# A change to a kernel

A Trainium2 kernel in Tile for eight cores. Each change is traced through the code before it is run; then its result is given, and at the end why.

## The inputs

From the reference program:

~~~python
kernel_name = 'mk_xattn_ffn_d1_seqx_r2_9a7529'
~~~

The reference program's inputs, by name, type and shape, before any split over the cores:

~~~text
x: bfloat16 [4, 1024, 512]
ctx_1024: bfloat16 [4, 1024, 512]
L0_ffn_weight: bfloat16 [512, 512]
~~~

## The kernel

This version passes the check below.

~~~python
import ml_dtypes
import numpy as np
import concourse.bass as bass
from concourse import mybir
from concourse.libnrt import logical_to_physical_core_id, get_dma_mask_from_physical, PhysicalAddress
BF = mybir.dt.bfloat16
F32 = mybir.dt.float32
ALU = mybir.AluOpType
ACTF = mybir.ActivationFunctionType
ET = mybir.EngineType
P = 128
D = 512
NJ = 4
OW = 64
LN_EPS = 1e-5
QOFF = 192.0
def input_shard_spec():
    return {
        "x": (("core_a", "core_b"), None, None),
        "ctx_1024": (("core_a", "core_b"), None, None),
        "L0_ffn_weight": (("core_a", "core_b", "hbm"), None),
    }
def _tables():
    h = np.array([[1.0]])
    while h.shape[0] < P:
        h = np.block([[h, h], [h, -h]])
    z = h.copy()
    z[:, 0] = 0.0
    return np.concatenate([z, h, z, -h, h, h, h, -h], 1).astype(ml_dtypes.bfloat16)
class _Chip:
    def __init__(self, arm):
        self.rank = arm.logical % 8
        self.base = arm.logical - self.rank
        self.arm = arm
    def to(self, rank):
        tgt = PhysicalAddress.from_phys(
            logical_to_physical_core_id(self.base + rank, self.arm.node_id_4), node_id=self.arm.node_id_4)
        return tgt, get_dma_mask_from_physical(self.arm.pa.phys, tgt.phys)
    def engines_from(self, rank):
        src = logical_to_physical_core_id(self.base + rank, self.arm.node_id_4)
        return bin(get_dma_mask_from_physical(src, self.arm.pa.phys)).count("1")
ARRIVE = [[(0, 2), (1,), (3,)], [(0,), (2,), (1,), (3,)], [(0,), (2,), (1,), (3,)], [(0,), (2,), (1,), (3,)]]
HALVED = (1, 2)
OWN = (0, 1, 2)
SHARERS = (1, 2, 2, 1)
DVE_KE = ()
DVE_Q = {(0, 0), (0, 1), (1, 0), (2, 0), (3, 0)}
DVE_XE = ()
ROTATE = (0, 1, 2)
ROTATE2 = (1, 2)
ORDER = """
KT0a KE0a LS0a LS0b LQ0 LR0 XQ0 KT0b KE0b LS1a Q0a Q0b KT1a KE1a LQ1 WABS SC0_0 XK1 LR1 XQ1 SM0_0 SC1_0 KT3a WT
SE1_0 Q1a XN1 KT2a KE2a XK2 AT0_0 X10 BF0 WY KE3a WC WS LS2a LQ2 AT1_0 SC1_2 SM1_2 SC2_0 LR2 WTR XK3 WE XT0 XE0
SE2_0 Q2a AT1_2 SC2_4 WX X11 LS3a SQ0 XN2 SD0 SM2_4 HD0 SQ1 SD1 MX0 LQ3 XQ2 QM0 AT2_0 QZ0 AT2_4 SC3_0 SE3_0 BF1 X12
SC3_6 LR3 BG1 XT1 QT0 Q3a SC3_4 RF0 XE1 HD1 BF2 BG2 QE0 FF0 RF1 OS0 SE3_4 XT2 AT3_0 SQ2 SD2 XN3 MX1 QM1 RF2 OUT0
SM3_6 SHIP0 QZ1 QT1 XE2 HD2 QE1 AT3_4 AT3_6 MX2 QM2 QZ2 FF1 XQ3 X13a XT3a XE3a X13b XT3b OS1 OUT1a SHIP1a XE3b OUT1b
QT2 QE2 SHIP1b HD3a HD3b MX3a SQ3 MX3b SD3 RF3 MF3 FF2 QM3 QZ3a QT3a OS2 OUT2a OUT2b QZ3b SHIP2a SHIP2b QE3a QT3b
FF3q FF3p QE3b FF3a OS3 OUT3a SHIP3a FF3b OUT3b SHIP3b
"""
def kernel(tc, ins, outs):
    nc = tc.nc
    x, ctx, w, out = ins["x"], ins["ctx_1024"], ins["L0_ffn_weight"], outs[0]
    h_dram = nc.inline_tensor(_tables(), name="hadamard_table")
    def par(eng):
        return eng.snap(eng.partition_id() % 2)
    with (
        tc.tile_pool(name="const", bufs=1) as const,
        tc.tile_pool(name="psT", bufs=2, space=bass.MemoryType.PSUM) as psT,
        tc.tile_pool(name="psS", bufs=2, space=bass.MemoryType.PSUM) as psS,
        tc.tile_pool(name="psA", bufs=2, space=bass.MemoryType.PSUM) as psA,
        tc.tile_pool(name="psH", bufs=1, space=bass.MemoryType.PSUM) as psH,
        tc.tile_pool(name="psO", bufs=1, space=bass.MemoryType.PSUM) as psO,
    ):
        def buf(name, *shape, dt=BF, p=P):
            return const.tile([p, *shape], dt, name=name)
        J = range(NJ)
        recv = buf("recv", NJ, 8, D)
        eye2 = buf("eye2", 2, 2, P)
        eye = eye2[:, 0, 0, :]
        tri = buf("tri", 2, P)
        mask = buf("mask", 2, P)
        hm = buf("hm", 2, 2, 2, P)
        zero = buf("zero", D)
        w_nat = buf("w_nat", D, p=OW)
        w_mine = buf("w_mine", 4, OW)
        wT = buf("wT", 8, 4, OW)
        KT = buf("KT", 2 * NJ, 4, P)
        Q = buf("Q", 2 * NJ, D)
        xs = [buf(f"xs{j}", 1 if j else 2, D) for j in J]
        ks = [buf(f"ks{j}", 1 if j else 2, D) for j in J]
        xq = [buf(f"xq{j}", D) for j in J]
        scT = [buf(f"scT{j}", 2 * j + 2, P) for j in J]
        x1 = [buf(f"x1{j}", D) for j in J]
        x1T = [buf(f"x1T{j}", 2, 2, P) for j in J]
        y = [buf(f"y{j}", D) for j in J]
        qT = [buf(f"qT{j}", 4, P) for j in J]
        junk = [buf(f"junk{j}", D) for j in J]
        epsc = buf("epsc", 3, dt=F32)
        warm = buf("warm", 1, dt=F32)
        def sm(nm, *shape):
            return [buf(f"{nm}{j}", *shape, dt=F32) for j in J]
        st, mv, rs, rr = sm("st", 2, 6), sm("mv", 2, 2), sm("rs", 2), sm("rr", 3, 2)
        nm, ss, fl, rf, mx, am, qm, osc = (sm(n, 1) for n in ("nm", "ss", "fl", "rf", "mx", "am", "qm", "osc"))
        with tc.collective(replica_groups=[list(range(8))], shared_outs=[recv[:], wT[:], KT[:], Q[:]], sems=6 + sum(len(g) for g in ARRIVE) + len(HALVED)) as cc, \
                tc.manual_schedule(engines={ET.PE, ET.Activation, ET.DVE, ET.Pool, ET.SP}):
            w_sem, sent, p_sems = cc.sems[0], cc.sems[1], cc.sems[2:6]
            out_sems, n = [], 6
            for j in J:
                out_sems.append({b: cc.sems[n + i] for i, g in enumerate(ARRIVE[j]) for b in g})
                n += len(ARRIVE[j])
            upper_sems = dict(zip(HALVED, cc.sems[n:]))
            def rows(t, j):
                return t[0, 256 * j:256 * j + 256, :].rearrange("(i q) d -> i q d", q=2)
            nc.vector.memset(zero[:], 0.0)
            def WU(n):
                pz = psS.tile([P, D], F32, name="ps")
                for _ in range(n):
                    nc.tensor.matmul(pz[:], zero[:, 0:P], zero[:], start=True, stop=True)
            WU(4)
            p_pe = par(nc.tensor)
            WU(1)
            nc.vector.memset(epsc[:, 0:1], LN_EPS)
            nc.vector.memset(epsc[:, 1:2], LN_EPS * D * 1e-10)
            nc.vector.memset(warm[:], 1.0)
            nc.scalar.activation(warm[:], warm[:], ACTF.Sqrt)
            for q in range(2):
                for t, src in ((xs, x), (ks, ctx)):
                    nc.sync.dma_start(out=t[0][:, q, :], in_=rows(src, 0)[:, q, :])
            p_act, p_sp = par(nc.scalar), par(nc.sync)
            for eng, p, load in ((nc.scalar, p_act, ((ks, ctx, 1), (xs, x, 1))),
                                 (nc.sync, p_sp, ((ks, ctx, 2), (xs, x, 2), (ks, ctx, 3), (xs, x, 3)))):
                for t, src, j in load:
                    eng.dma_start(out=t[j][:], in_=rows(src, j)[:, bass.ds(p, 1), :])
                    if eng is nc.scalar and t is xs:
                        eng.dma_start(out=w_nat[:], in_=w[:, :])
            nc.sync.dma_start(out=hm[:], in_=h_dram[:, :].rearrange("p (a b c f) -> p a b c f", a=2, b=2, c=2))
            nc.gpsimd.memset(eye2[:], 1.0)
            nc.gpsimd.memset(eye2[:, 1, 1, :], -1.0)
            nc.gpsimd.affine_select(eye2[:], eye2[:], [[0, 4], [1, P]], ALU.is_equal, 0.0, base=0, channel_multiplier=-1)
            nc.gpsimd.memset(tri[:], 1.0)
            nc.gpsimd.affine_select(tri[:], tri[:], [[1, 2], [1, P]], ALU.is_gt, 0.0, base=0, channel_multiplier=-1)
            p_pool = par(nc.gpsimd)
            own_pool = bass.ds(p_pool, 1)
            nc.gpsimd.tensor_copy(mask[:, 0, :], tri[:, 1, :])
            nc.gpsimd.tensor_copy(mask[:, 1:2, :], tri[:, own_pool, :])
            live, got = {}, {}
            u1 = {j: buf(f"u{j}", D) for j in ROTATE}
            u2 = {j: buf(f"v{j}", D) for j in ROTATE2}
            mx2 = buf("mx2", 2, dt=F32)
            ws = buf("ws", 4, dt=F32, p=OW)
            wabs, wa, wb, wq = (buf(n, D, p=OW) for n in ("wabs", "wa", "wb", "wq"))
            def WABS():
                nc.scalar.activation(wabs[:], w_nat[:], ACTF.Abs, accum_out=ws[:, 0:1])
            def WT():
                v = nc.vector
                v.tensor_scalar(ws[:, 0:1], ws[:, 0:1], 1.0 / D, 1e-5, ALU.mult, ALU.max)
                v.reciprocal(ws[:, 1:2], ws[:, 0:1])
                v.tensor_scalar(ws[:, 2:3], ws[:, 0:1], 1.0 / 7.0, None, ALU.mult)
                v.tensor_scalar(ws[:, 3:4], ws[:, 0:1], -QOFF / 7.0, None, ALU.mult)
            def WY():
                nc.scalar.activation(wa[:], w_nat[:], ACTF.Copy, bias=QOFF, scale=ws[:, 1:2])
            def WC():
                nc.vector.tensor_scalar(wb[:], wa[:], QOFF + 1.0, QOFF - 1.0, ALU.min, ALU.max)
            def WS():
                nc.scalar.activation(wq[:], wb[:], ACTF.Identity, bias=ws[:, 3:4], scale=ws[:, 2:3])
            def WTR():
                live["w"] = pw = psT.tile([P, 4, OW], BF, name="pT")
                for c in range(4):
                    nc.tensor.transpose(pw[:, c, :], wq[:, c * P:(c + 1) * P], eye[0:OW, 0:OW])
            def WE():
                nc.scalar.copy(w_mine[:], live["w"][:])
            def WX():
                for arm in tc.SwitchCoreId([ET.Pool], n=256):
                    chip = _Chip(arm)
                    free, sends = 0xFFFF, []
                    for r in sorted(range(8), key=lambda r: bin(chip.to(r)[1]).count("1")):
                        tgt, m = chip.to(r)
                        mine = [e for e in range(16) if (m & free) >> e & 1][:2]
                        assert len(mine) == 2
                        em = sum(1 << e for e in mine)
                        free &= ~em
                        sends.append(bass.RemoteDMATransfer(
                            dma_engine_mask=em, srcs=[w_mine[:]],
                            dsts=[bass.Dst(wT[:, chip.rank, :, :], rid=tgt.rid, pnc=tgt.pnc, write_sem=w_sem.sem)]))
                    cc.remote_dma_fused(sends, local_sem=sent)
                cc.wait_inc(w_sem, 16, acquire=[wT[:]])
            def KTt(j, q):
                live["kt", j, q] = pk = psT.tile([P, 4, P], BF, name="pT")
                for c in range(4):
                    nc.tensor.transpose(pk[:, c, :], ks[j][:, q, c * P:(c + 1) * P], eye)
            def KE(j, q):
                pk = live["kt", j, q]
                if (j, q) in DVE_KE:
                    nc.vector.tensor_copy(KT[:, 2 * j + q, :, :], pk[:])
                else:
                    nc.scalar.copy(KT[:, 2 * j + q, :, :], pk[:])
            def mine(j):
                return 1 if j else 2
            def sibling(t, j, sem, also=()):
                for arm in tc.SwitchCoreId([ET.Pool], n=256):
                    chip = _Chip(arm)
                    tgt, m = chip.to(chip.rank ^ 1)
                    assert bin(m).count("1") == chip.engines_from(chip.rank ^ 1) == 16
                    cc.remote_dma(t[:, 2 * j + 1], t[:, 2 * j], remote_sem=p_sems[sem], local_sem=sent,
                                  pid=tgt.pnc, routing_id=tgt.rid, dma_engine_mask=m)
                got.setdefault(sem, []).append(t[:, 2 * j + 1])
                if len(got[sem]) == SHARERS[sem]:
                    cc.wait_inc(p_sems[sem], 16 * len(got[sem]), acquire=got[sem])
            def XK(j):
                sibling(KT, j, j - 1)
            def XN(j):
                sibling(Q, j, j)
            def LS(j, q):
                nc.vector.bn_stats(st[j][:, q, :], xs[j][:, q, :])
                nc.vector.bn_aggr(mv[j][:, q, :], st[j][:, q, :])
            def LQ(j):
                nc.scalar.activation(rs[j][:, 0:mine(j)], mv[j][:, 0:mine(j), 1], ACTF.Sqrt, bias=epsc[:, 0:1])
            def LR(j):
                v = slice(0, mine(j))
                nc.vector.reciprocal(rr[j][:, 0, v], rs[j][:, v])
                nc.vector.scalar_tensor_tensor(rr[j][:, 1, v], mv[j][:, v, 0], -1.0, rr[j][:, 0, v], ALU.mult, ALU.mult)
            def QA(j, q):
                e = nc.vector if (j, q) in DVE_Q else nc.gpsimd
                e.tensor_scalar(Q[:, 2 * j + q, :], xs[j][:, q, :], rr[j][:, 0, q:q + 1], rr[j][:, 1, q:q + 1],
                                ALU.mult, ALU.add)
            def XQ(j):
                v, own = slice(0, mine(j)), slice(0, 1) if j else own_pool
                nc.gpsimd.tensor_scalar(rr[j][:, 2, v], rr[j][:, 0, v], 1.0, None, ALU.add)
                nc.gpsimd.tensor_scalar(xq[j][:].rearrange("p (o d) -> p o d", o=1), xs[j][:, own, :],
                                        rr[j][:, 2, own], rr[j][:, 1, own], ALU.mult, ALU.add)
                nc.gpsimd.tensor_scalar(nm[j][:], mv[j][:, own, 0], -1.0, None, ALU.mult)
            def group(j, g):
                return 2 if j < 2 or g >= 4 else 4
            def block(j, i):
                return (0, 1, 2, 4, 3, 5, 6, 7)[i] if j == 3 else i
            def SC(j, g):
                m = group(j, g)
                live["s", j, g] = ps = psS.tile([P, m, P], F32, name="ps")
                for k in range(m):
                    for c in range(4):
                        rhs = KT[:, 2 * j, c, :] if j else KT[:, 0:2, c, :][:, bass.ds(p_pe, 1), :]
                        nc.tensor.matmul(ps[:, k, :], KT[:, block(j, g + k), c, :], rhs, start=(c == 0), stop=(c == 3))
            def SE(j, g):
                m = group(j, g)
                nc.scalar.copy(scT[j][:, g:g + m, :], live["s", j, g][:])
            def SM(j, g):
                nc.vector.tensor_tensor(scT[j][:, g:g + 2, :], live["s", j, g][:], mask[:], ALU.mult)
            def AT(j, g):
                nb = 2 * j + 2
                if g == 0:
                    live["a", j] = psA.tile([P, D], F32, name="pa")
                for b in range(g, g + group(j, g)):
                    nc.tensor.matmul(live["a", j][:], scT[j][:, b, :], Q[:, block(j, b), :], start=(b == 0), stop=(b == nb - 1))
            def X1(j):
                nc.vector.tensor_tensor(x1[j][:], live["a", j][:], xq[j][:], ALU.add)
            def SQ(j):
                nc.scalar.activation(junk[j][:], x1[j][:], ACTF.Square, bias=nm[j][:], accum_out=ss[j][:])
            def SD(j):
                nc.scalar.activation(fl[j][:], ss[j][:], ACTF.Sqrt, bias=epsc[:, 1:2], scale=1e-10)
            def butterfly(dst, src, dim):
                v = [t[:].rearrange("p (a c f) -> p a c f", a=2, c=2) for t in (dst, src)]
                sel = (lambda t, i: t[:, i, :, :]) if dim == 0 else (lambda t, i: t[:, :, i, :])
                for i, op in enumerate((ALU.add, ALU.subtract)):
                    nc.gpsimd.tensor_tensor(sel(v[0], i), sel(v[1], 0), sel(v[1], 1), op)
            def BFLY(j):
                butterfly(u1[j], x1[j], 0)
            def BFLY2(j):
                butterfly(u2[j], u1[j], 1)
            def XT(j):
                if j in u1:
                    u = u2.get(j, u1[j])
                    live["xt", j] = pt = psT.tile([P, 2, 2, P], BF, name="pT")
                    for b in range(2):
                        for a in range(2):
                            c = 2 * a + b
                            nc.tensor.transpose(pt[:, b, a, :], u[:, c * P:(c + 1) * P], eye)
                    return
                live["xt", j] = pt = psT.tile([P, 2, 2, P], F32, name="pT")
                for b in range(2):
                    for a in range(2):
                        c = 2 * a + b
                        nc.tensor.matmul(pt[:, b, :, :], x1[j][:, c * P:(c + 1) * P], eye2[:, a, :, :],
                                         start=(a == 0), stop=(a == 1))
            def XE(j):
                nc.scalar.copy(x1T[j][:], live["xt", j][:])
            def HD(j):
                live["h", j] = ph = psH.tile([P, 2, 2, P], F32, name="ph")
                for a in range(2):
                    for b in range(2):
                        if j in u2:
                            nc.tensor.matmul(ph[:, a, b, :], x1T[j][:, b, a, :], hm[:, a, b if a else 0, b if not a else 0, :],
                                             start=True, stop=True)
                            continue
                        nc.tensor.matmul(ph[:, a, :, :], x1T[j][:, b, a, :], hm[:, a, b, :, :],
                                         start=(b == 0), stop=(b == 1))
            def MX(j):
                nc.vector.tensor_reduce(mx[j][:], live["h", j][:].rearrange("p a c f -> p (a c f)"),
                                        mybir.AxisListType.X, ALU.max, apply_absolute_value=True)
            def QM(j):
                nc.vector.tensor_scalar(am[j][:], mx[j][:], fl[j][:], 1.0 / 7.0, ALU.max, ALU.mult)
                nc.vector.reciprocal(qm[j][:], am[j][:])
            def RF(j):
                nc.vector.reciprocal(rf[j][:], fl[j][:])
            def QZ(j):
                nc.scalar.activation(y[j][:], live["h", j][:].rearrange("p a c f -> p (a c f)"), ACTF.Copy,
                                     bias=QOFF, scale=qm[j][:])
            def OS(j):
                nc.gpsimd.tensor_scalar(osc[j][:], am[j][:], rf[j][:], 7.0 * 1e-5, ALU.mult, ALU.mult)
            def QT(j):
                live["qt", j] = py = psT.tile([P, 4, P], BF, name="pT")
                for c in range(4):
                    nc.tensor.transpose(py[:, c, :], y[j][:, c * P:(c + 1) * P], eye)
            def QE(j):
                nc.vector.tensor_scalar(qT[j][:], live["qt", j][:], -QOFF, 7.0, ALU.add, ALU.min)
            def FF(j, lo, hi):
                live["o", j, lo] = po = psO.tile([P, hi - lo, OW], F32, name="po")
                for c in range(4):
                    nc.tensor.matmul(po[:], qT[j][:, c, :], wT[:, lo:hi, c, :], start=(c == 0), stop=(c == 3))
            def FFh(part):
                lo = 0 if part in "pa" else 4
                if part in "pq":
                    live["o", 3, lo] = (psS if lo else psO).tile([P, 4, OW], F32, name="ps" if lo else "po")
                for c in (0, 1) if part in "pq" else (2, 3):
                    nc.tensor.matmul(live["o", 3, lo][:], qT[3][:, c, :], wT[:, lo:lo + 4, c, :],
                                     start=(c == 0), stop=(c == 3))
            def X1h(j, b):
                v = lambda t: t.rearrange("p (a c f) -> p a c f", a=2, c=2)[:, :, b, :]
                nc.vector.tensor_tensor(v(x1[j][:]), v(live["a", j][:]), v(xq[j][:]), ALU.add)
            def XTh(j, b):
                live["xt", j, b] = pt = psT.tile([P, 2, P], F32, name="pT")
                for a in range(2):
                    c = 2 * a + b
                    nc.tensor.matmul(pt[:], x1[j][:, c * P:(c + 1) * P], eye2[:, a, :, :], start=(a == 0), stop=(a == 1))
            def XEh(j, b):
                if b in DVE_XE:
                    nc.vector.tensor_copy(x1T[j][:, b, :, :], live["xt", j, b][:])
                else:
                    nc.scalar.copy(x1T[j][:, b, :, :], live["xt", j, b][:])
            def HDh(j, a):
                live["h", j, a] = ph = (psH, psS)[a].tile([P, 2, P], F32, name=("ph", "ps")[a])
                for b in range(2):
                    nc.tensor.matmul(ph[:], x1T[j][:, b, a, :], hm[:, a, b, :, :], start=(b == 0), stop=(b == 1))
            def MXh(j, a):
                nc.vector.tensor_reduce(mx2[:, a:a + 1], live["h", j, a][:].rearrange("p c f -> p (c f)"),
                                        mybir.AxisListType.X, ALU.max, apply_absolute_value=True)
            def MF3():
                nc.vector.tensor_scalar(mx[3][:], mx2[:, 0:1], fl[3][:], 1.0 / 7.0, ALU.max, ALU.mult)
            def QM3():
                nc.vector.tensor_scalar(am[3][:], mx2[:, 1:2], 1.0 / 7.0, mx[3][:], ALU.mult, ALU.max)
                nc.vector.reciprocal(qm[3][:], am[3][:])
            def QZh(j, a):
                ph = live["h", j, a][:].rearrange("p c f -> p (c f)")
                yh = y[j][:, 256 * a:256 * a + 256]
                if a:
                    nc.vector.tensor_scalar(yh, ph, qm[j][:], QOFF, ALU.mult, ALU.add)
                else:
                    nc.scalar.activation(yh, ph, ACTF.Copy, bias=QOFF, scale=qm[j][:])
            def QTh(j, a):
                live["qt", j, a] = py = psT.tile([P, 2, P], BF, name="pT")
                for c in range(2):
                    nc.tensor.transpose(py[:, c, :], y[j][:, (2 * a + c) * P:(2 * a + c + 1) * P], eye)
            def QEh(j, a):
                nc.vector.tensor_scalar(qT[j][:, 2 * a:2 * a + 2, :], live["qt", j, a][:], -QOFF, 7.0, ALU.add, ALU.min)
            def OUT(j, lo, hi):
                po = (live["o", j, lo][:] if j == 3 else live["o", j, 0][:, lo:hi, :]).rearrange("p r e -> p (r e)")
                s = slice(lo * OW, hi * OW)
                nc.vector.scalar_tensor_tensor(recv[:, j, 0, s], po, osc[j][:], x1[j][:, s], ALU.mult, ALU.add)
            own_slots = [w_mine[:]] + [t[:, 2 * j] for t in (KT, Q) for j in J[1:]]
            def SHIP(j, lo, hi):
                s = slice(lo * OW, hi * OW)
                for arm in tc.SwitchCoreId([ET.Pool], n=256):
                    chip = _Chip(arm)
                    if chip.rank == 0:
                        if j == 3 and lo:
                            cc.wait_inc(sent, 7 * 16, acquire_for_writing=own_slots, block_collective=True)
                        continue
                    tgt, m = chip.to(0)
                    second = j in HALVED and chip.rank == 5
                    cc.remote_dma(recv[:, j, chip.rank, s], recv[:, j, 0, s],
                                  remote_sem=upper_sems[j] if second else out_sems[j][chip.rank // 2], local_sem=sent,
                                  pid=tgt.pnc, routing_id=tgt.rid, dma_engine_mask=m)
                    if j == 3 and lo:
                        cc.wait_inc(sent, 7 * 16 + 7 * bin(m).count("1"), block_collective=True,
                                    acquire_for_writing=[recv[:, :, 0, :], *own_slots])
            def STORE():
                for arm in tc.SwitchCoreId([ET.Pool, ET.SP], n=256):
                    chip = _Chip(arm)
                    if chip.rank:
                        continue
                    inc = [chip.engines_from(r) if r else 0 for r in range(8)]
                    for j in J:
                        oj = out[:, 256 * j:256 * j + 256, :].rearrange("b (i q) d -> i b q d", q=2)
                        rj = recv[:, j, :, :].rearrange("p (b q) d -> p b q d", q=2)
                        if j in OWN:
                            nc.sync.dma_start(out=oj[:, 0, 0, :], in_=rj[:, 0, 0, :])
                        for g in ARRIVE[j]:
                            if j in HALVED and g == (2,):
                                for q in range(2):
                                    cc.wait_inc(upper_sems[j] if q else out_sems[j][2], 2 * inc[4 + q],
                                                acquire=[recv[:, j, 4 + q, :]])
                                    nc.sync.dma_start(out=oj[:, 2, q, :], in_=rj[:, 2, q, :])
                                continue
                            cc.wait_inc(out_sems[j][g[0]],
                                        (2 if j else 1) * sum(inc[2 * b] + inc[2 * b + 1] for b in g),
                                        acquire=[recv[:, j, max(1, 2 * b):2 * b + 2, :] for b in g])
                            for b in g:
                                q = slice(1, 2) if j in OWN and b == 0 else slice(0, 2)
                                nc.sync.dma_start(out=oj[:, b, q, :], in_=rj[:, b, q, :])
            q_of = {"a": 0, "b": 1}
            half = {"": (0, 8), "a": (0, 4), "b": (4, 8)}
            per_j = {"BF": BFLY, "BG": BFLY2, "LQ": LQ, "LR": LR, "XK": XK, "XN": XN, "XQ": XQ, "X1": X1, "SQ": SQ, "SD": SD, "XT": XT, "XE": XE, "HD": HD,
                     "MX": MX, "QM": QM, "RF": RF, "QZ": QZ, "OS": OS, "QT": QT, "QE": QE}
            per_q = {"KT": KTt, "KE": KE, "LS": LS, "Q": QA}
            per_g = {"SC": SC, "SE": SE, "SM": SM, "AT": AT}
            per_half = {"FF": FF, "OUT": OUT, "SHIP": SHIP}
            halves = {"X1": X1h, "XT": XTh, "XE": XEh, "HD": HDh, "MX": MXh, "QZ": QZh, "QT": QTh, "QE": QEh}
            last = {"MF": MF3, "QM": QM3}
            once = {"WABS": WABS, "WT": WT, "WY": WY, "WC": WC, "WS": WS, "WTR": WTR, "WE": WE, "WX": WX}
            for step in ORDER.split():
                if step[:2] == "WU":
                    WU(int(step[2:]))
                    continue
                if step in once:
                    once[step]()
                    continue
                k = next(i for i, c in enumerate(step) if c.isdigit() and not (step[:2] == "X1" and i == 1))
                op, j, rest = step[:k], int(step[k]), step[k + 1:]
                if step[:3] == "FF3":
                    FFh(rest)
                elif j == 3 and op in halves and rest:
                    halves[op](j, q_of[rest])
                elif j == 3 and op in last:
                    last[op]()
                elif op in per_j:
                    per_j[op](j)
                elif op in per_q:
                    per_q[op](j, q_of[rest])
                elif op in per_g:
                    per_g[op](j, int(rest[1:]))
                else:
                    per_half[op](j, *half[rest])
            STORE()
~~~

## The check

Each version is built for the chip and then run in the instruction-level simulator with its race detector on. The run must end, and the outputs must be finite and agree with the reference within bounds. A version can fail by a data race, a semaphore race, a deadlock, NaN or inf, wrong values, a read of memory that it has not written, or a refusal by the build. The simulator fills memory that was never written with NaN and refuses most reads of bytes that still belong to an earlier tile. Tile gives a tile its slot at its first write; tiles of one tag take their slots in the order in which the code first writes them, while other ready work may be reordered; a deadlock over slots is found when the kernel is built. The race detector takes semaphore waits and drains, with what follows from them, as order. Queue order serves between TensorE's matmuls and transposes, except in the row-tile case below; on another engine it does not order a compute instruction's write after an earlier compute instruction's read, whatever the distance. It also counts as data races, when nothing orders them, two engines on one PSUM bank and 32-partition quadrant, reads included; two matmuls from different row tiles of one tiling mode into one bank and quadrant; and two Pool instructions in which different Q7 cores both read or both write the same 16 partitions, the cores being counted from each operand's start partition. A wait on an engine's compute instruction covers its earlier compute instructions. Most reads of SBUF or PSUM bytes last written under another tensor's name are refused, padding included.

## Change 1, to the kernel above

~~~diff
--- before.py
+++ after.py
@@ -101,13 +101,15 @@
             return [buf(f"{nm}{j}", *shape, dt=F32) for j in J]
         st, mv, rs, rr = sm("st", 2, 6), sm("mv", 2, 2), sm("rs", 2), sm("rr", 3, 2)
         nm, ss, fl, rf, mx, am, qm, osc = (sm(n, 1) for n in ("nm", "ss", "fl", "rf", "mx", "am", "qm", "osc"))
-        with tc.collective(replica_groups=[list(range(8))], shared_outs=[recv[:], wT[:], KT[:], Q[:]], sems=6 + sum(len(g) for g in ARRIVE) + len(HALVED)) as cc, \
+        with tc.collective(replica_groups=[list(range(8))], shared_outs=[recv[:], wT[:], KT[:], Q[:]], sems=5 + sum(len(g) for g in ARRIVE) + len(HALVED)) as cc, \
                 tc.manual_schedule(engines={ET.PE, ET.Activation, ET.DVE, ET.Pool, ET.SP}):
             w_sem, sent, p_sems = cc.sems[0], cc.sems[1], cc.sems[2:6]
             out_sems, n = [], 6
             for j in J:
-                out_sems.append({b: cc.sems[n + i] for i, g in enumerate(ARRIVE[j]) for b in g})
-                n += len(ARRIVE[j])
+                gs = ARRIVE[j] if j else ARRIVE[j][:-1]
+                out_sems.append({b: cc.sems[n + i] for i, g in enumerate(gs) for b in g})
+                n += len(gs)
+            out_sems[0].update({b: p_sems[0] for b in ARRIVE[0][-1]})
             upper_sems = dict(zip(HALVED, cc.sems[n:]))
             def rows(t, j):
                 return t[0, 256 * j:256 * j + 256, :].rearrange("(i q) d -> i q d", q=2)
@@ -401,7 +403,8 @@
                                     nc.sync.dma_start(out=oj[:, 2, q, :], in_=rj[:, 2, q, :])
                                 continue
                             cc.wait_inc(out_sems[j][g[0]],
-                                        (2 if j else 1) * sum(inc[2 * b] + inc[2 * b + 1] for b in g),
+                                        (2 if j else 1) * sum(inc[2 * b] + inc[2 * b + 1] for b in g)
+                                        + (16 if out_sems[j][g[0]] is p_sems[0] else 0),
                                         acquire=[recv[:, j, max(1, 2 * b):2 * b + 2, :] for b in g])
                             for b in g:
                                 q = slice(1, 2) if j in OWN and b == 0 else slice(0, 2)
~~~

### Trace

1. The diff, in order.
 - `sems=6 + ...` becomes `sems=5 + ...`: one semaphore fewer.
 - The `out_sems` loop gives j=0 only `ARRIVE[0][:-1]`; `out_sems[0].update({b: p_sems[0] for b in ARRIVE[0][-1]})` maps b=3 of j=0 to `p_sems[0]`, which is `cc.sems[2]`.
 - In `STORE`, the wait value grows by 16 where the semaphore is `p_sems[0]`.
 No buffer, bank, tag or shape changes.

2. Count of semaphores. `ARRIVE` has lengths 3, 4, 4, 4, sum 15; `HALVED` has 2. Before: 6+15+2 = 23. After: 22. Indices: n=6; j=0 takes 6, 7 (groups (0,2) and (1,)), n=8; j=1 takes 8..11; j=2 takes 12..15; j=3 takes 16..19; n=20; `cc.sems[20:]` holds 20 and 21 for `upper_sems`. Total 22, in range and without overlap. The count closes.

3. Who else uses `p_sems[0]`? `XK(j)` calls `sibling(KT, j, j - 1)`, so XK1 uses sem 0, XK2 sem 1, XK3 sem 2. `XN(j)` calls `sibling(Q, j, j)`, so XN1 uses sem 1, XN2 sem 2, XN3 sem 3. `SHARERS` = (1, 2, 2, 1) agrees. So `p_sems[0]` on every core receives 16 from its sibling's XK1, and the wait there is `cc.wait_inc(p_sems[0], 16, acquire=[KT[:, 3]])`, traced at XK1 in ORDER.

4. Who adds to `p_sems[0]` on rank 0 under the change? `SHIP(0, 0, 8)` on ranks 6 and 7 has `chip.rank // 2` = 3, so `out_sems[0][3]` is `p_sems[0]`, and the target is rank 0. `second` is false because 0 is not in `HALVED`. Increments are inc[6]+inc[7], the engine counts of those routes. So rank 0's semaphore ends at 16+inc[6]+inc[7].

5. Does the final wait value match? If `wait_inc` takes absolute thresholds, 16+inc[6]+inc[7] is the full total; all arrivals must be in. The `sent` waits use 7*16 and then 7*16+7*count as totals without intervening waits, and `sent` is incremented by 7 sibling sends or shares, so totals counted from zero are the convention seen. The value is the full sum, so the acquire of `recv[:, 0, 6:8, :]` is sound in itself.

6. Can rank 0's first wait, value 16, be met by increments other than the sibling's? The sibling of rank 0 is rank 1, which sends KT block 3 at XK1. Ranks 6 and 7 send SHIP0 after their own OUT0, which needs their own pipeline: AT0, X10, QE0, FF0, the wT receive. FF0 reads `wT`, so rank 6 has passed `cc.wait_inc(w_sem, 16, acquire=[wT[:]])`. That wait needs every core's WX send, rank 0's included.

7. Does rank 0's WX send come after its own `p_sems[0]` wait? In ORDER, `XK1` precedes `WX`: "LR0 ... SC0_0 XK1 LR1 XQ1 ... WTR XK3 WE ... WX". `XK`'s send and its wait are both issued through Pool with `tc.SwitchCoreId([ET.Pool])`, as is WX. If the wait of XK1 stands on the Pool queue, rank 0's weight send follows it in program order, and ranks 6 and 7 cannot ship before rank 0 has passed 16.

8. Is that wait on Pool? `cc.wait_inc` takes no engine argument; `acquire` names a buffer. In STORE it is called inside arms for Pool and SP. The engine it lands on is not printed. If it sits on a collective queue in traced order, WX's `remote_dma_fused` still follows. If it were attached only to consumers, PE's SC1_2 reads KT[:,3], and SC1_2 precedes WTR on PE, a transpose WX's `w_mine` depends on. By ORDER: "AT1_0 SC1_2 SM1_2 SC2_0 LR2 WTR". SC1_2 takes `block(1, 2)`, `block(1, 3)`, hence KT[:, 3]. PE program order then WTR, WE, WX: the chain also holds there.

9. Chain in full: rank 0's wait at 16, then rank 0's WX, then w_sem on ranks 6 and 7, then FF0, OUT0, SHIP0, then the increments. A detector that follows semaphore order sees every foreign increment after the wait it might otherwise meet. w_sem's 16 is 8 senders at 2 engines, so the full value includes rank 0's. The suspicion of a mixed wait closes.

10. On other cores the sends bring `p_sems[0]` only the sibling's 16. On rank 0, both later increments come from two senders and are awaited as a sum, as `out_sems` sums were for two ranks. `is p_sems[0]` compares the identity of list elements: `cc.sems[2:6]` was sliced once and `p_sems[0]` stored in the dict, so the object is the same. For j=0 g=(3,) only, 16 is added.

11. Deadlock: rank 0's STORE wait needs nothing new. The remaining doubt is whether the builder accepts one semaphore fed by both sibling and ship at different route masks; `p_sems[1]` already serves two sends, and the printed code sums differing counts. The riskiest access is the XK1 wait at 16 on rank 0, closed by the w_sem chain. The forecast is a pass.

Verdict before the run: it passes the check (chance of passing: 77 in 100).

### Result

The version deadlocked.

~~~text
concourse.bass_interp.DeadlockException: Deadlock detected!
 Core 0 deadlocked waiting for Sem96 (barrier_Pool_Activation_PE_DVE_SP_gather), sem=3 is_ge 4 in instruction I-15821
 Core 0 deadlocked waiting for Sem97 (barrier_Pool_Activation_PE_DVE_SP_release), sem=0 is_ge 1 in instruction I-15813
~~~

## Trying a fix

Core 0's Sem96 gather holds 3 of 4 arrivals, so one engine never reaches the barrier, and Sem97 stays at 0 behind it. No line printed names the missing engine; SP, which issues STORE's loads, is likely. `cc.wait_inc` declares a further gain, not an absolute threshold. On rank 0, XK1 announces 16 on `p_sems[0]`; STORE then announces 16+inc[6]+inc[7] more, 32+inc[6]+inc[7] together. Rank 1 supplies 16 and SHIP0 supplies inc[6]+inc[7], so 16 never arrive. The added `+ (16 if ...)` set this off. A repair must announce only SHIP0's gain in STORE. XK1's announcement has to stay, since PE's read of `KT[:, 3]` needs it. Every other slot is announced once per arm, so the slip stands nowhere else.

~~~diff
--- before.py
+++ after.py
@@ -404,6 +404,5 @@
                                 continue
                             cc.wait_inc(out_sems[j][g[0]],
-                                        (2 if j else 1) * sum(inc[2 * b] + inc[2 * b + 1] for b in g)
-                                        + (16 if out_sems[j][g[0]] is p_sems[0] else 0),
+                                        (2 if j else 1) * sum(inc[2 * b] + inc[2 * b + 1] for b in g),
                                         acquire=[recv[:, j, max(1, 2 * b):2 * b + 2, :] for b in g])
                             for b in g:
~~~

Rank 0's announced total becomes 16+inc[6]+inc[7], exactly what arrives. SHIP0's increments follow PE's wait at SC1_2 through WTR, WE, WX, `w_sem` and FF0, so the early wait for 16 stays ordered. The remaining risk is on the other ranks: the join after STORE pads `p_sems[0]` there, beside PE's wait for the sibling's 16. The deadlock may have hidden that, which lowers the chance somewhat. Chance of passing: 77 in 100.

The patched version passed the check.

The run confirms the sum: once `STORE` announces only inc[6]+inc[7], core 0 finishes and no race is reported, nor does the pad that the forecast feared on the other ranks show as one (the patched version was not run on a chip). The patch cures the fault and gives up nothing of the change: the slot stays shared and the count stays at 22 semaphores. No other place needs mending. The run does not name the engine that was missing; SP remains likely. What SP issues in `STORE` are not loads, as the forecast called them, but stores from `recv` to `out`.

## Why change 1 failed

The deciding rule is that each `cc.wait_inc` adds its count to what was already announced on that semaphore; this is how the tool defines `wait_inc`, and the printed code does not show it. Before the change b=3 of j=0 had a semaphore of its own, announced once on core 0, so a gain and a total from zero were the same number. A chip would wait for the same missing increments; the Trainium skill's page "Debugging Trainium Hangs" lists unsatisfiable semaphore waits as a cause.

The trace in hindsight. Step 5 went wrong: "If `wait_inc` takes absolute thresholds, 16+inc[6]+inc[7] is the full total". The `sent` waits were taken as proof, yet 7*16 and 7*16+7*count stand in different arms, not one after the other; each arm announces on `sent` only once, so a gain and a total from zero read alike there. The name `wait_inc`, and the fact that this change is the first to announce one semaphore twice on one core, called for testing the other reading.

Step 11's "needs nothing new" falls with it: the wait needed 16 more increments than any line sends.

Step 7 supposed that XK's wait might stand on the Pool queue; the call comes after the Switch, and without `block_collective=True` it executes nothing on any engine. Step 8's other path holds: SC1_2 reads `KT[:, 3]`, and WTR, WE and WX follow. So closing the mixed-wait suspicion in step 9 stands, on that path, and the pass of the patched version agrees. The index counts in step 2 are right.

To carry over. When a change makes a second `cc.wait_inc` use a semaphore that already has one, give it only the increments it adds, then compare the sum of all announced gains on that core with the sum of increments sent there.
